# A change to a kernel

A Trainium2 kernel in raw Bass. Each change is traced through the code before it is run; then its result is given, and at the end why.

## The kernel

This version passes the check below. Parts that the changes do not touch are left out, as marked.

~~~python
from contextlib import ExitStack
import concourse.bass as bass
from concourse import mybir
F32 = mybir.dt.float32
BF16 = mybir.dt.bfloat16
I32 = mybir.dt.int32
I16 = mybir.dt.int16
ALU = mybir.AluOpType
ACT = mybir.ActivationFunctionType
AX_X = mybir.AxisListType.X
P = 128
HEADS = 8
PARTS = 3
WIN = P // PARTS
ROWS_W = WIN * PARTS
TILES = 4
ROWS = P * TILES
RING = 4
EPS = 1e-5
Z_EPS = 1e-6
CLIP = 5.0
ROUND = 1.5 * 2.0 ** 23
def graph_attention_then_sage_kernel(nc, x, src, dst, edge_attr_t, Wq, bq, Wk, bk, We, be, Wv, bv,
                                     Wl, bl, Wr, gamma, beta, out):
    N, D = x.shape
    E = src.shape[0]
    DH = D // HEADS
    KV = 2 * D
    KVQ = 3 * D
    MSG = D + HEADS
    NB = -(-(-(-E // ROWS)) // RING) * RING
    RINGS = NB // RING
    G = -(-N // ROWS)
    NT = G * TILES
    NPAD = G * ROWS
    FULL = N // P
    REST = N - FULL * P
    USED = -(-N // P)
    LASTB = NB - RING
    STRIDE = (RINGS - 2) // (G - 1)
    BPG = STRIDE * RING
    LATE = RING - 1
    QCH = NB // 4
    WHOLE = E // ROWS
    assert G % 2 == 1 and NB % 4 == 0 and QCH <= P and WHOLE > 3 * QCH and N + WIN <= NPAD and N < 2 ** 15
    assert RINGS - 2 == STRIDE * (G - 1)
    def start_of(b):
        return min(b * ROWS, E - ROWS) if isinstance(b, int) else b * ROWS
    def only_repeats(b):
        return isinstance(b, int) and repeated_partitions(b) == P
    def gathers(k, w, j):
        return w * sum(not only_repeats(b) for b in range(k, NB, RING)) + (j + 1)
    def repeated_partitions(b):
        return min(max(b * ROWS - (E - ROWS), 0), ROWS) // TILES
    kv_tab = nc.dram_tensor("kv_tab", [NPAD, KV], F32, kind="Internal").ap()
    q_tab = nc.dram_tensor("q_tab", [NPAD * PARTS, D], BF16, kind="Internal").ap()
    rel_tab = nc.dram_tensor("rel_tab", [NB, ROWS], I16, kind="Internal").ap()
    h1_tab = nc.dram_tensor("h1_tab", [NPAD, D], F32, kind="Internal").ap()
    def node_rows(table, g):
        return table[bass.ds(g * ROWS, ROWS), :].rearrange("(t p) f -> p t f", p=P)
    def edges(vec, b):
        return vec[bass.ds(start_of(b), ROWS)]
    with ExitStack() as ctx:
        def sb(name, shape, dt=F32):
            return ctx.enter_context(nc.sbuf_tensor(name, shape, dt))
        def sem(name):
            return ctx.enter_context(nc.semaphore(name))
# ... lines 68 to 91 left out
        def setup_only(columns):
            taken[0] += columns
            return h_flat[:, taken[0] - columns:taken[0]]
        rel_f = setup_only(4 * ROWS).rearrange("q (c e) -> q c e", c=4)
        dst_nat = setup_only(4 * ROWS).bitcast(I32).rearrange("q (c e) -> q c e", c=4)
        rel_nat = setup_only(2 * ROWS).bitcast(I16).rearrange("q (c e) -> q c e", c=4)
        diag_mn, diag_mx = setup_only(NB), setup_only(NB)
        base_r, span_r = setup_only(NB)[0:1, :], setup_only(NB)[0:1, :]
# ... lines 100 to 111 left out
        idx = sb("idx", [P, RING, TILES], I32)
        dst_row = sb("dst_row", [ROWS_W, RING, ROWS], I16)
        q_win = sb("q_win", [ROWS_W, RING, D], BF16)
        ea_t = sb("ea_t", [D + 1, RING, ROWS])
        sel = sb("sel", [P, 2, TILES, WIN])
        sel_t = sb("sel_t", [ROWS_W, 2, TILES, P], BF16)
# ... lines 118 to 125 left out
        normed = sb("normed", [P, 2, TILES, D])
        h_t = sb("h_t", [D + 1, 2, ROWS])
        kvq_out = sb("kvq_out", [P, 2, TILES, KVQ])
        q_out = sb("q_out", [P, 2, TILES, PARTS, D], BF16)
        q_rest = sb("q_rest", [P, 2, TILES, D])
        h_out = q_rest
        rz = sb("rz", [P, 2, TILES * HEADS])
        acc_stage = kvq_out[:, 0, :, :].rearrange("p t f -> p (t f)")[:, 0:ROWS]
        node_squares = kvq_out[:, 1, :, :].rearrange("p t f -> p (t f)")[:, 0:TILES * D].rearrange("p (t f) -> p t f", f=D)
        first_mean, mean_b, scale_b, shift_b, mean_sq = (sb(name, [P, D]) for name in (
            "first_mean", "mean_b", "scale_b", "shift_b", "mean_sq"))
        psum = ctx.enter_context(nc.psum_tensor("psum", [P, 8, 512], F32))
# ... lines 138 to 180 left out
        s_qrest = sem("s_qrest")
        s_qmid = sem("s_qmid")
        s_qlow = sem("s_qlow")
        s_kvst = [sem(f"s_kvst{k}") for k in range(2)]
        s_qst = [sem(f"s_qst{k}") for k in range(2)]
        s_e = sem("s_e")
        s_q = sem("s_q")
# ... lines 188 to 214 left out
        s_acc1 = sem("s_acc1")
        s_pass1 = sem("s_pass1")
        s_zero_ps = sem("s_zero_ps")
        s_own_ld = sem("s_own_ld")
        s_own_ps = sem("s_own_ps")
        s_own_t = sem("s_own_t")
        s_fst = sem("s_fst")
        s_own_lin = sem("s_own_lin")
        s_lin = sem("s_lin")
        s_deg_step = sem("s_deg_step")
        s_neigh = sem("s_neigh")
        s_hh = sem("s_hh")
        s_first = sem("s_first")
        s_first_step = sem("s_first_step")
        s_hc = sem("s_hc")
        s_fsq = sem("s_fsq")
        s_stat = sem("s_stat")
        s_bn_step = sem("s_bn_step")
        s_var = sem("s_var")
        s_bstd = sem("s_bstd")
        s_shift = sem("s_shift")
        s_scaled = sem("s_scaled")
        s_shifted = sem("s_shifted")
        s_o = sem("s_o")
        s_out = sem("s_out")
        CONSTS = 13
        PADDED, IOTAS, IDENTITY, ONE, ONE_ROWS, CLEARED = 1, 4, 6, 9, 13, 14
        X_FIRST, X_LOADS = 3, 4
        def passes(eng):
            eng.wait_ge(s_base, 1)
            return eng.value_load(passes_i[0:1, 0:1], min_val=1, max_val=N // WIN + 1)
        def base_of(eng, b, w):
            first = eng.value_load(base_i[0:1, bass.ds(b, 1)], min_val=0, max_val=N - 1)
            node = first + w * WIN
            return (node + (node > N) * (N - node)).with_bounds(min_val=0, max_val=N)
        def orderly(eng):
            eng.wait_ge(s_base, 1)
            return eng.value_load(orderly_i[0:1, 0:1], min_val=0, max_val=1)
        def edge_steps(eng, w, step, in_order=None, midway=(), behind=()):
            def one(b, k, j):
                step(b, k, w * NB + b, w * RINGS + j,
                     isinstance(b, int) and b == 0, isinstance(b, int) and b == NB - 1, j)
            def rings(g, i0, i1):
                with eng.Fori(i0, i1) as i:
                    j = i + (g * STRIDE + 1)
                    for k in range(RING):
                        one(j * RING + k, k, j)
            def between(stages, g):
                due = [(late, fn) for late, fn in stages if not (isinstance(g, int) and g < late)]
                if due:
                    with eng.If(in_order == 1):
                        for late, fn in due:
                            fn(g - late)
            def group_rings(g):
                if any(not (isinstance(g, int) and g < late) for late, fn in midway):
                    rings(g, 0, STRIDE // 2)
                    between(midway, g)
                    rings(g, STRIDE // 2, STRIDE)
                else:
                    rings(g, 0, STRIDE)
                between(behind, g)
            latest = max([late for late, fn in list(midway) + list(behind)], default=0)
            for k in range(RING):
                one(k, k, 0)
            for g in range(latest):
                group_rings(g)
            with eng.Fori(latest, G - 1) as g:
                group_rings(g)
            between(midway, G - 1)
            for k in range(RING):
                one(LASTB + k, k, RINGS - 1)
        def other_groups(eng, in_order, stages):
            with eng.If(in_order == 0):
                with eng.Fori(0, G - 1) as g:
                    for left, fn in stages:
                        fn(g)
                for left, fn in stages:
                    if left < 0:
                        fn(G - 1)
            most = max(left for left, fn in stages)
            if most > 0:
                for left, fn in stages:
                    if left == 0:
                        fn(G - 1)
                with eng.If(in_order == 1):
                    for g in range(G - 1 - most, G - 1):
                        for left, fn in stages:
                            if g + left >= G - 1:
                                fn(g)
            for left, fn in stages:
                if left > 0 or left == most == 0:
                    fn(G - 1)
        def added(g, turns):
            return turns * NB + 2 if turns is not None else g * BPG + (BPG + LATE + 2)
        def node_stages(eng, *stages):
            depth = max(behind for behind, fn in stages)
            start = max(2, depth + depth % 2)
            rounds = (G - start) // 2
            def apart(s):
                for behind, fn in stages:
                    if 0 <= s - behind < G:
                        fn(s - behind, (s - behind) % 2, (s - behind) // 2)
            for s in range(start):
                apart(s)
            with eng.Fori(0, rounds) as r:
                for s in (start, start + 1):
                    for behind, fn in stages:
                        fn(r * 2 + (s - behind), (s - behind) % 2, r + (s - behind) // 2)
            for s in range(start + 2 * rounds, G + depth):
                apart(s)
        def stores(k):
            return 16 * ((G + 1 - k) // 2 + 1)
        def used_rows(g, t):
            return min(max(N - g * ROWS - t * P, 0), P)
        def is_last(g):
            return isinstance(g, int) and g == G - 1
        def group(g):
            return bass.ds(g * TILES, TILES)
        block = ctx.enter_context(nc.Block())
        @block.sync
        def _(sp):
            for s, count in ((s_e, 2), (s_q, 2), (s_kq, RING), (s_kqe, 2), (s_msg, RING),
                             (s_agg, 2), (s_acc, 2), (s_agg1, RING), (s_acc1, 2), (s_sel1, 2),
                             (s_ht_ps, 2), (s_ht, 2), (s_kvq, 2), (s_kvq_out, 2), (s_qhigh, 2), (s_qrest, 2), (s_qlow, 2),
                             (s_kvst[0], 16), (s_kvst[1], 16), (s_qst[0], 16), (s_qst[1], 16),
                             (s_mt, 1), (s_hout, 1), (s_h1, 1), (s_h1st, 16),
                             (s_own_ps, 1), (s_own_t, 1), (s_own_lin, 1), (s_lin, 1), (s_hh, 1), (s_stat, 1)):
                sp.sem_inc(s, count)
            sp.dma_start(dst_nat[0:QCH, 0:3, :],
                         dst[0:3 * QCH * ROWS].rearrange("(c q e) -> q c e", c=3, e=ROWS)).then_inc(s_dst_nat, 16)
            sp.dma_start(dst_nat[0:WHOLE - 3 * QCH, 3, :],
                         dst[3 * QCH * ROWS:WHOLE * ROWS].rearrange("(q e) -> q e", e=ROWS)).then_inc(s_dst_nat, 16)
            for b in range(WHOLE, NB):
                sp.dma_start(dst_nat[b - 3 * QCH:b - 3 * QCH + 1, 3, :],
                             edges(dst, b).rearrange("(a e) -> a e", a=1)).then_inc(s_dst_nat, 16)
            tile_rows = lambda t0, t1: x[t0 * P:t1 * P, :].rearrange("(t p) f -> p t f", p=P)
            sp.dma_start(x_sb[:, 0:X_FIRST * TILES, :], tile_rows(0, X_FIRST * TILES)).then_inc(s_x_first, 16)
            row = lambda v: v.rearrange("(a d) -> a d", a=1)
            for to, of in ((wkvq[0:D, KV:KVQ], Wq), (wkvq[D:D + 1, KV:KVQ], row(bq)),
                           (wkvq[0:D, 0:D], Wk), (wkvq[0:D, D:KV], Wv), (wkvq[D:D + 1, 0:D], row(bk)),
                           (wkvq[D:D + 1, D:KV], row(bv)), (wl_in[:, :], Wl), (wr_in[:, :], Wr),
                           (we[0:D, :], We), (we[D:D + 1, :], row(be)),
                           (wr[D:D + 1, :], row(bl)), (gamma_b[:, :], row(gamma).to_broadcast([P, D])),
                           (beta_b[:, :], row(beta).to_broadcast([P, D]))):
                sp.dma_start(to, of).then_inc(s_const, 16)
            chunk = -(-(FULL - X_FIRST * TILES) // X_LOADS)
            for t0 in range(X_FIRST * TILES, FULL, chunk):
                t1 = min(t0 + chunk, FULL)
                sp.dma_start(x_sb[:, t0:t1, :], tile_rows(t0, t1)).then_inc(s_x, 16)
            sp.wait_ge(s_pool, PADDED)
            sp.dma_start(x_sb[0:REST, FULL, :], x[FULL * P:N, :]).then_inc(s_x, 16)
            sp.wait_ge(s_rel, 1)
            sp.dma_start(rel_tab.rearrange("(c q) e -> q c e", c=4), rel_nat[0:QCH, :, :]).then_inc(s_relst, 16)
            def store_kv(g, k, j):
                sp.wait_ge(s_kvq_out, g + 3)
                sp.dma_start(node_rows(kv_tab, g), kvq_out[:, k, :, 0:KV]).then_inc(s_kvst[k], 16)
            def store_q(g, k, j):
                sp.wait_ge(s_qlow, g + 3)
                sp.dma_start(q_tab[bass.ds(g * ROWS * PARTS, ROWS * PARTS), :]
                             .rearrange("(t p s) f -> p t (s f)", p=P, s=PARTS),
                             q_out[:, k, :, :, :].rearrange("p t s f -> p t (s f)")).then_inc(s_qst[k], 16)
            node_stages(sp, (0, store_kv), (1, store_q))
            with sp.Fori(0, passes(sp)) as w:
                def load(b, k, n, turn, first, last, j):
                    sp.wait_ge(s_kq, n + 1)
                    if not only_repeats(b):
                        sp.dma_start(idx[:, k, :], edges(src, b).rearrange("(p t) -> p t", t=TILES)).then_inc(s_idx[k], 16)
                    sp.wait_ge(s_msg, n + 1)
                    sp.dma_start(ea_t[0:D, k, :], edge_attr_t[:, bass.ds(start_of(b), ROWS)]).then_inc(s_ea[k], 16)
                    if first:
                        sp.wait_ge(s_relst, 16)
                        for i in range(2):
                            sp.wait_ge(s_qst[i], stores(i))
                    sp.dma_start(dst_row[:, k, :], rel_tab[bass.ds(b, 1), :]
                                 .to_broadcast([ROWS_W, ROWS])).then_inc(s_dstrow[k], 16)
                    sp.dma_start(q_win[:, k, :],
                                 q_tab[bass.ds(base_of(sp, b, w) * PARTS, ROWS_W), :]).then_inc(s_qwin[k], 16)
                edge_steps(sp, w, load)
            turns, in_order = passes(sp), orderly(sp)
            sp.wait_ge(s_msg, turns * NB + RING)
            sp.sem_inc(s_gate, 1)
            with sp.Fori(0, turns) as w:
                def load1(b, k, n, turn, first, last, j):
                    if only_repeats(b):
                        return
                    sp.wait_ge(s_agg1, n + 1)
                    sp.dma_start(idx[:, k, :], edges(src, b).rearrange("(p t) -> p t", t=TILES)).then_inc(s_idx1[k], 16)
                def load_own(g):
                    sp.wait_ge(s_h1st, 16 * (G + 1))
                    sp.wait_ge(s_own_ps, g + 1)
                    sp.sem_inc(s_gate, 1)
                    sp.dma_start(normed[:, 0, :, :], node_rows(h1_tab, g)).then_inc(s_own_ld, 16)
                edge_steps(sp, w, load1, in_order, midway=[(0, load_own)])
            other_groups(sp, in_order, [(-1, load_own)])
            def store_out(g, k, j):
                sp.wait_ge(s_o, g + 1)
                if is_last(g):
                    for t in range(TILES):
                        rows = used_rows(g, t)
                        if rows:
                            at = g * ROWS + t * P
                            sp.dma_start(out[at:at + rows, :], h_sb[0:rows, g * TILES + t, :]).then_inc(s_out, 16)
                else:
                    sp.dma_start(node_rows(out, g), h_sb[:, group(g), :]).then_inc(s_out, 16)
            node_stages(sp, (0, store_out))
            sp.wait_ge(s_out, 16 * (G - 1 + USED - (G - 1) * TILES))
        @block.gpsimd
        def _(pool):
            def made(ins, count=[0]):
                ins.then_inc(s_pool, 1)
                count[0] += 1
                pool.wait_ge(s_pool, count[0])
            made(pool.memset(x_sb[:, FULL:NT, :], 0.0))
            made(pool.iota(iota_i[:, :], pattern=[[1, WIN]], base=0, channel_multiplier=0))
            made(pool.iota(due_i, pattern=[[ROWS, G], [0, BPG]], base=0, channel_multiplier=0))
            made(pool.iota(iota_pi[:, :], pattern=[[0, 1]], base=0, channel_multiplier=1))
            made(pool.memset(ident[:, :], 0.0))
            made(pool.affine_select(out=ident[:, :], in_=ident[:, :], compare_op=ALU.not_equal, fill=1.0, base=0,
                                    pattern=[[-1, P]], channel_multiplier=1))
            made(pool.memset(ones[:, :], 1.0))
            made(pool.memset(eps[:, :], EPS))
            made(pool.memset(zero[:, :], 0.0))
            made(pool.memset(wl[:, :], 0.0))
            made(pool.memset(wl[D:D + 1, D:D + 1], 1.0))
            made(pool.memset(h_t[D:D + 1, :, :], 1.0))
            made(pool.memset(ea_t[D:D + 1, :, :], 1.0))
            made(pool.memset(acc[:, :], 0.0))
            def third_part(g, k, j):
                pool.wait_ge(s_qmid, g + 1)
                pool.sem_inc(s_gate, 1)
                pool.tensor_tensor(q_out[:, k, :, 2, :], q_rest[:, k, :, :], q_out[:, k, :, 1, :],
                                   ALU.subtract).then_inc(s_qlow, 1)
            node_stages(pool, (0, third_part))
            for k in range(2):
                pool.wait_ge(s_kvst[k], stores(k))
            with pool.Fori(0, passes(pool)) as w:
                def gather(b, k, n, turn, first, last, j):
                    if only_repeats(b):
                        return
                    pool.wait_ge(s_idx[k], gathers(k, w, j) * 16)
                    pool.sem_inc(s_gate, 1)
                    pool.wait_ge(s_msg, n + 1)
                    pool.sem_inc(s_gate, 1)
                    for t in range(TILES):
                        pool.indirect_dma_start(
                            out=kv_slot[k][:, t, :], out_offset=None, in_=kv_tab[:, :],
                            in_offset=bass.IndirectOffsetOnAxis(ap=idx[:, k, t:t + 1], axis=0)).then_inc(s_kv[k], 16)
                edge_steps(pool, w, gather)
            pool.wait_ge(s_acc0, 1)
            for k in range(RING):
                pool.memset(h1_slot[k][:, :, D:D + 1], 1.0).then_inc(s_ones_col, 1)
                pool.wait_ge(s_ones_col, k + 1)
            pool.wait_ge(s_h1st, 16 * (G + 1))
            with pool.Fori(0, passes(pool)) as w:
                def gather1(b, k, n, turn, first, last, j):
                    if only_repeats(b):
                        return
                    pool.wait_ge(s_idx1[k], gathers(k, w, j) * 16)
                    pool.sem_inc(s_gate, 1)
                    for t in range(TILES):
                        pool.indirect_dma_start(
                            out=h1_slot[k][:, t, 0:D], out_offset=None, in_=h1_tab[:, :],
                            in_offset=bass.IndirectOffsetOnAxis(ap=idx[:, k, t:t + 1], axis=0)).then_inc(s_h1g[k], 16)
                edge_steps(pool, w, gather1)
            pool.wait_ge(s_shift, 1)
            def shift(g, k, j):
                rows = h_sb[:, group(g), :]
                pool.wait_ge(s_scaled, g + 1)
                pool.sem_inc(s_gate, 1)
                pool.tensor_tensor(rows, rows, shift_b[:, :].unsqueeze(1).to_broadcast([P, TILES, D]),
                                   ALU.add).then_inc(s_shifted, 1)
            node_stages(pool, (0, shift))
        @block.tensor
        def _(pe):
# ... lines 489 to 504 left out
            def turn_normed(g, k, j):
                pe.wait_ge(s_normed, g + 1)
                pe.wait_ge(s_kvq_out, g + 1)
                for t in range(TILES):
                    mm = pe.transpose(node_banks[k][0:D, t, KVQ:KVQ + P], normed[:, k, t, :], ident[:, :])
                mm.then_inc(s_ht_ps, 1)
            def project(k, tiles):
                for t in tiles:
                    mm = pe.matmul(node_banks[k][:, t, 0:KVQ], h_t[:, k, t * P:(t + 1) * P], wkvq[:, :],
                                   start=True, stop=True)
                return mm
            def project_most(g, k, j):
                pe.wait_ge(s_ht, g + 3)
                project(k, range(TILES - 1))
            def project_last(g, k, j):
                project(k, [TILES - 1]).then_inc(s_kvq, 1)
# ... lines 521 to 523 left out
            pe.wait_ge(s_rel_out, 4)
            node_stages(pe, (3, project_most), (2, turn_normed), (3, project_last))
            pe.wait_ge(s_kvq_out, G + 2)
            turns, in_order = passes(pe), orderly(pe)
            def turn_sums(g):
                pe.wait_ge(s_mst, g + 1)
                pe.wait_ge(s_hout, g + 1)
                for t in range(TILES):
                    mm = pe.transpose(b_node[:, t * MSG:(t + 1) * MSG], acc_stage[0:MSG, t * P:(t + 1) * P],
                                      ident[0:MSG, 0:MSG])
                mm.then_inc(s_mt, 1)
            with pe.Fori(0, turns) as w:
                def aggregate(k, n):
                    pe.wait_ge(s_msg, n + 1 + RING)
                    pe.wait_ge(s_acc, n + 1)
                    for t in range(TILES):
                        mm = pe.matmul(b_agg[k % 2][0:MSG, 0:WIN], msg[:, k % 2, t, :], sel[:, k % 2, t, :],
                                       start=(t == 0), stop=(t == TILES - 1))
                    mm.then_inc(s_agg, 1)
                def step(b, k, n, turn, first, last, j):
                    edge = ea_t[:, k, :].rearrange("c (p t) -> c t p", t=TILES)
                    pe.wait_ge(s_ea[k], (turn + 1) * 16)
# ... lines 546 to 557 left out
                    if not first:
                        aggregate((k - 1) % RING, n - 1)
                    if last:
                        aggregate(k, n)
                edge_steps(pe, w, step, in_order, midway=[(1, turn_sums)])
            other_groups(pe, in_order, [(0, turn_sums)])
            def own_product(g):
                pe.wait_ge(s_own_ld, g * 16 + 16)
                pe.wait_ge(s_own_t, g + 1)
                for t in range(TILES):
                    mm = pe.transpose(b_own_t[0:D, t * P:(t + 1) * P], normed[:, 0, t, :], ident[:, :])
                mm.then_inc(s_own_ps, 1)
                pe.wait_ge(s_own_t, g + 2)
                pe.wait_ge(s_hh, g + 1)
                for t in range(TILES):
                    mm = pe.matmul(b_own[:, t * D:(t + 1) * D], h_t[:, 0, t * P:(t + 1) * P], wr[:, :],
                                   start=True, stop=True)
                mm.then_inc(s_own_lin, 1)
            def neighbour_product(g):
                pe.wait_ge(s_fst, g + 1)
                pe.wait_ge(s_hh, g + 1)
                for t in range(TILES):
                    mm = pe.matmul(b_neigh[:, t * (D + 1):(t + 1) * (D + 1)], acc_stage[0:D + 1, t * P:(t + 1) * P], wl[:, :],
                                   start=True, stop=True)
                mm.then_inc(s_lin, 1)
                if not is_last(g):
                    with pe.If(g == 0):
                        pe.wait_ge(s_hh, 2)
                        pe.matmul(b_first[:, 0:TILES * D], ones[:, :], h_sb[:, group(0), :], start=True,
                                  stop=True).then_inc(s_first, 1)
            def sum_group(g):
                pe.wait_ge(s_hc, g + 1)
                pe.wait_ge(s_fsq, g + 1)
                if is_last(g):
                    for t in range(TILES):
                        rows = used_rows(g, t)
# ... lines 594 to 607 left out
            with pe.Fori(0, turns) as w:
                def step1(b, k, n, turn, first, last, j):
                    if not only_repeats(b):
                        pe.wait_ge(s_h1g[k], gathers(k, w, j) * (16 * TILES))
                    pe.wait_ge(s_sel1, n + 3)
                    pe.wait_ge(s_acc1, n + 1)
                    for t in range(TILES):
                        mm = pe.matmul(b_agg[k % 2][0:D + 1, 0:WIN], h1_slot[k][:, t, :], sel[:, k % 2, t, :],
                                       start=(t == 0), stop=(t == TILES - 1))
                    mm.then_inc(s_agg1, 1)
# ... lines 618 to 620 left out
        def _(act):
            def deviation(k):
                return nc.scalar.activation(node_sq[:, k, :], node_sq[:, k, :], ACT.Sqrt, bias=eps[:, 0:1], scale=1.0 / D)
            act.wait_ge(s_const, 16 * CONSTS)
            nc.scalar.mul(wkvq[:, KV:KVQ], wkvq[:, KV:KVQ], float(DH) ** -0.5).then_inc(s_wq, 1)
            act.wait_ge(s_rel_t, 1)
            for c in range(4):
                nc.scalar.copy(dst_rel0[:, c * QCH:(c + 1) * QCH, :].rearrange("p q t -> p t q"),
                               bank[4 + c][:, 0:TILES * QCH].rearrange("p (t q) -> p t q", t=TILES)).then_inc(s_rel_out, 1)
            act.wait_ge(s_pool, ONE)
            def root(g, k, j):
                act.wait_ge(s_sqsum, g + 1)
                deviation(k).then_inc(s_std, 1)
            def rows_out(g, k, j):
                act.wait_ge(s_kvq, g + 3)
                act.wait_ge(s_kvst[k], (j + 1) * 16)
                act.wait_ge(s_qrest, g + 1)
                nc.scalar.copy(kvq_out[:, k, :, :], node_banks[k][:, :, 0:KVQ]).then_inc(s_kvq_out, 1)
            def square(g, k, j):
                act.wait_ge(s_cent, g + 1)
                nc.scalar.activation(squares[:, k, :, :], centred[:, k, :, :], ACT.Square).then_inc(s_sq, 1)
            def cut_off(g, k, j):
                act.wait_ge(s_ht_ps, g + 3)
                act.wait_ge(s_kvq, g + 1)
                nc.scalar.activation(h_t[0:D, k, :].rearrange("f (t p) -> f t p", p=P),
                                     node_banks[k][0:D, :, KVQ:KVQ + P], ACT.Relu).then_inc(s_ht, 1)
            def second_part(g, k, j):
                act.wait_ge(s_qrest, g + 3)
                nc.scalar.copy(q_out[:, k, :, 1, :], q_rest[:, k, :, :]).then_inc(s_qmid, 1)
            node_stages(act, (2, cut_off), (1, root), (3, rows_out), (0, square), (4, second_part))
            turns, in_order = passes(act), orderly(act)
            def stage_sums(g, turns=None):
                columns = acc[:, bass.ds(g * ROWS, ROWS)]
                act.wait_ge(s_acc, added(g, turns))
                act.wait_ge(s_mt, g + 1)
                act.sem_inc(s_gate, 1)
                nc.scalar.copy(acc_stage[0:MSG, :], columns).then_inc(s_mst, 1)
                act.wait_ge(s_mst, g + 1)
                act.sem_inc(s_gate, 1)
                nc.scalar.copy(columns, zero[0:MSG, :].to_broadcast([MSG, ROWS])).then_inc(s_clear, 1)
            def normalise(g):
                act.wait_ge(s_msq_step, g * 2 + 2)
                deviation(0).then_inc(s_mstd, 1)
                act.wait_ge(s_mrstd, g + 1)
                act.wait_ge(s_h1st, g * 16 + 16)
                for t in range(TILES):
                    made = nc.scalar.activation(normed[:, 0, t, :], centred[:, 0, t, :], ACT.Relu, scale=node_r[:, 0, t:t + 1])
                made.then_inc(s_h1, 1)
                act.wait_ge(s_h1, g + 2)
                nc.scalar.dma_start(node_rows(h1_tab, g), normed[:, 0, :, :]).then_inc(s_h1st, 16)
            with act.Fori(0, turns) as w:
                def step(b, k, n, turn, first, last, j):
                    act.wait_ge(s_clip, n + 1)
                    act.wait_ge(s_agg, n + 1)
                    nc.scalar.activation(msg[:, k % 2, :, D:MSG], score[:, :].rearrange("p (t h) -> p t h", h=HEADS),
                                         ACT.Exp).then_inc(s_exp, 1)
                edge_steps(act, w, step, in_order, midway=[(2, normalise)], behind=[(0, stage_sums)])
            other_groups(act, in_order, [(0, lambda g: stage_sums(g, turns)), (1, normalise)])
            def own_transposed(g):
                act.wait_ge(s_own_ps, g + 2)
                act.wait_ge(s_own_lin, g + 1)
                nc.scalar.copy(h_t[0:D, 0, :], b_own_t[0:D, :]).then_inc(s_own_t, 1)
            def stage_and_square(g, turns=None):
                act.wait_ge(s_acc1, added(g, turns))
                act.wait_ge(s_lin, g + 1)
                act.sem_inc(s_gate, 1)
                nc.scalar.copy(acc_stage[0:D + 1, :], acc[0:D + 1, bass.ds(g * ROWS, ROWS)]).then_inc(s_fst, 1)
                act.wait_ge(s_hc, g + 1)
                act.wait_ge(s_stat, g + 1)
                act.sem_inc(s_gate, 1)
                nc.scalar.activation(node_squares, h_sb[:, group(g), :], ACT.Square).then_inc(s_fsq, 1)
            with act.Fori(0, turns) as w:
                edge_steps(act, w, lambda b, k, n, turn, first, last, j: None, in_order,
                           midway=[(0, own_transposed)], behind=[(0, stage_and_square)])
            other_groups(act, in_order, [(-1, own_transposed), (0, lambda g: stage_and_square(g, turns))])
# ... lines 696 to 698 left out
        def _(dve):
            def per_node(v):
                return v.unsqueeze(2).to_broadcast([P, TILES, D])
            def per_feature(v):
                return v.unsqueeze(1).to_broadcast([P, TILES, D])
            def counted(s_step, before):
                count = [0]
                def step(ins):
                    count[0] += 1
                    ins.then_inc(s_step, 1)
                    dve.wait_ge(s_step, before + count[0])
                return step
            def spread(rows, k, own_step, done):
                own_step(nc.vector.reduce_sum(node_sum[:, k, :], rows, AX_X))
                dve.sem_inc(s_gate, 1)
                nc.vector.scalar_tensor_tensor(out=centred[:, k, :, :], in0=per_node(node_sum[:, k, :]), scalar=-1.0 / D,
                                               in1=rows, op0=ALU.mult, op1=ALU.add).then_inc(done, 1)
            step = counted(s_win_step, 0)
            dve.wait_ge(s_dst_nat, 16 * (2 + NB - WHOLE))
            step(nc.vector.tensor_reduce(col_mn[0:QCH, :], dst_nat[0:QCH, :, :], AX_X, ALU.min))
            step(nc.vector.tensor_reduce(col_mx[0:QCH, :], dst_nat[0:QCH, :, :], AX_X, ALU.max))
            dve.wait_ge(s_pool, IDENTITY)
            for c in range(4):
# ... lines 722 to 724 left out
            for c in range(4):
                nc.vector.tensor_scalar(rel_f[0:QCH, c, :], dst_nat[0:QCH, c, :], col_mn[0:QCH, c:c + 1],
                                        None, ALU.subtract).then_inc(s_rel_f, 1)
            dve.wait_ge(s_rel_f, 4)
            nc.vector.tensor_copy(rel_nat[0:QCH, :, :], rel_f[0:QCH, :, :]).then_inc(s_rel, 1)
            step(nc.vector.tensor_copy(iota_p, iota_pi))
            step(nc.vector.tensor_scalar(third, iota_p, (PARTS - 1) / 2.0, 1.0 / PARTS, ALU.subtract, ALU.mult))
            step(nc.vector.tensor_scalar(third, third, ROUND, None, ALU.add))
            step(nc.vector.tensor_scalar(row_node[:, :], third, ROUND, -float(WIN), ALU.subtract, ALU.add))
            nc.vector.tensor_copy(iota_w[:, :], iota_i[:, :])
            dve.wait_ge(s_bc, 1)
            step(nc.vector.tensor_copy(base_r, bank[2][0:1, 0:NB]))
            step(nc.vector.tensor_tensor(span_r, bank[3][0:1, 0:NB], base_r, ALU.subtract))
            step(nc.vector.tensor_reduce(span_m, span_r, AX_X, ALU.max))
            step(nc.vector.tensor_scalar(span_m, span_m, (WIN - 1) / 2.0, 1.0 / WIN, ALU.subtract, ALU.mult))
            step(nc.vector.tensor_scalar(span_m, span_m, ROUND, None, ALU.add))
            step(nc.vector.tensor_scalar(span_m, span_m, ROUND, 1.0, ALU.subtract, ALU.add))
            step(nc.vector.tensor_copy(passes_i[0:1, :], span_m))
            step(nc.vector.tensor_tensor(early[:, LATE:NB], due_i[:, 0:NB - LATE], base_r[:, LATE:NB], ALU.is_gt))
            step(nc.vector.tensor_reduce(early_m, early[:, LATE:NB], AX_X, ALU.max))
            step(nc.vector.tensor_tensor(early_m, early_m, span_m, ALU.add))
            nc.vector.tensor_scalar(orderly_i[0:1, :], early_m, 1.0, None, ALU.is_equal)
# ... lines 747 to 750 left out
            nc.vector.tensor_copy(wr[0:D, :], bank[0][0:D, P:P + D]).then_inc(s_wt_sb, 1)
            def sum_squares(g, k, j):
                dve.wait_ge(s_sq, g + 1)
                nc.vector.reduce_sum(node_sq[:, k, :], squares[:, k, :, :], AX_X).then_inc(s_sqsum, 1)
            def sum_features(g, k, j):
                if isinstance(g, int) and g == 0:
                    dve.wait_ge(s_x_first, 16)
                if isinstance(g, int) and g == X_FIRST:
                    dve.wait_ge(s_x, 16 * (X_LOADS + 1))
                nc.vector.reduce_sum(node_sum[:, k, :], x_sb[:, group(g), :], AX_X).then_inc(s_sum_step, 1)
            def centre(g, k, j):
                dve.wait_ge(s_sum_step, g + 1)
                dve.sem_inc(s_gate, 1)
                nc.vector.scalar_tensor_tensor(out=centred[:, k, :, :], in0=per_node(node_sum[:, k, :]), scalar=-1.0 / D,
                                               in1=x_sb[:, group(g), :], op0=ALU.mult, op1=ALU.add).then_inc(s_cent, 1)
            def factors_of(g, k, j):
                dve.wait_ge(s_std, g + 1)
                nc.vector.reciprocal(node_r[:, k, :], node_sq[:, k, :]).then_inc(s_rstd_step, 1)
            def scale(g, k, j):
                dve.wait_ge(s_rstd_step, g + 1)
                dve.wait_ge(s_ht_ps, g + 1)
                nc.vector.tensor_tensor(normed[:, k, :, :], centred[:, k, :, :], per_node(node_r[:, k, :]),
                                        ALU.mult).then_inc(s_normed, 1)
            def first_of_q(g, k, j):
                dve.wait_ge(s_kvq_out, g + 3)
                dve.wait_ge(s_qst[k], (j + 1) * 16)
                dve.sem_inc(s_gate, 1)
                nc.vector.tensor_copy(q_out[:, k, :, 0, :], kvq_out[:, k, :, KV:KVQ]).then_inc(s_qhigh, 1)
            def rest_of_q(g, k, j):
                dve.wait_ge(s_qhigh, g + 3)
                dve.wait_ge(s_qlow, g + 1)
                nc.vector.tensor_tensor(q_rest[:, k, :, :], kvq_out[:, k, :, KV:KVQ], q_out[:, k, :, 0, :],
                                        ALU.subtract).then_inc(s_qrest, 1)
            node_stages(dve, (2, scale), (0, sum_features), (1, sum_squares), (0, centre), (4, first_of_q), (1, factors_of), (4, rest_of_q))
            dve.wait_ge(s_rel_out, 4)
            step = counted(s_place_step, 0)
            for b in range(WHOLE, NB):
                rep = repeated_partitions(b)
                if rep:
                    step(nc.vector.memset(dst_rel0[0:rep, b, :], -1.0 - WIN))
            def place_windows():
                return nc.vector.tensor_scalar(dst_rel[:, :, :], dst_rel0[:, :, :], float(WIN), None, ALU.add)
            step(place_windows())
            def move_windows(done, w, turned):
                nc.vector.tensor_scalar(dst_rel[:, :, :], dst_rel[:, :, :], float(WIN), None,
                                        ALU.subtract).then_inc(done, 1)
                if turned:
                    nc.vector.tensor_scalar(row_node[:, :], row_node[:, :], float(WIN), None, ALU.add).then_inc(done, 1)
                dve.wait_ge(done, (w + 1) * (2 if turned else 1))
            def select(b, k):
                return nc.vector.tensor_tensor(
                    sel[:, k % 2, :, :], iota_w[:, :].unsqueeze(1).to_broadcast([P, TILES, WIN]),
                    dst_rel[:, bass.ds(b, 1), :].rearrange("p a t -> p (a t)").unsqueeze(2).to_broadcast([P, TILES, WIN]),
                    ALU.is_equal)
            def add_sums(b, k, w, n, rows, s_from, credit, s_done):
                at = acc[0:rows, bass.ds(base_of(dve, b, w), WIN)]
                dve.wait_ge(s_from, n + 1 + credit)
                dve.wait_ge(s_done, n + 2)
                dve.sem_inc(s_gate, 1)
                nc.vector.tensor_tensor(at, at, b_agg[k % 2][0:rows, 0:WIN], ALU.add).then_inc(s_done, 1)
            dve.wait_ge(s_pool, CLEARED)
            turns, in_order = passes(dve), orderly(dve)
# ... lines 813 to 826 left out
            def centre1(g):
                rows = x_sb[:, group(g), :]
                dve.wait_ge(s_res, g + 1)
                dve.wait_ge(s_h1, g + 1)
                dve.sem_inc(s_gate, 1)
                spread(rows, 0, counted(s_msum_step, g), s_mcent)
                dve.wait_ge(s_mcent, g + 1)
                own_step = counted(s_msq_step, g * 2)
                own_step(nc.vector.tensor_tensor(node_squares, centred[:, 0, :, :], centred[:, 0, :, :], ALU.mult))
                nc.vector.reduce_sum(node_sq[:, 0, :], node_squares, AX_X).then_inc(s_msq_step, 1)
            def factors(g):
                dve.wait_ge(s_mstd, g + 1)
                nc.vector.reciprocal(node_r[:, 0, :], node_sq[:, 0, :]).then_inc(s_mrstd, 1)
            with dve.Fori(0, turns) as w:
                move_windows(s_pass, w, True)
                def select_t(b, k, n, turn):
                    dve.wait_ge(s_dstrow[k], (turn + 1) * 16)
                    dve.wait_ge(s_q, n + 1)
                    nc.vector.tensor_scalar(sel_t[:, k % 2, :, :], dst_row[:, k, :].rearrange("w (p t) -> w t p", t=TILES),
                                            row_node[0:ROWS_W, 0:1], None, ALU.is_equal).then_inc(s_sel_t, 1)
                def step(b, k, n, turn, first, last, j):
                    if first:
                        select_t(b, k, n, turn)
# ... lines 850 to 854 left out
                    nc.vector.tensor_tensor(p3, kv_slot[k][:, :, 0:D], b_q[k % 2][:, 0:TILES * D]
                                            .rearrange("p (t f) -> p t f", f=D), ALU.mult).then_inc(s_kq, 1)
                    if not last:
                        select_t(b + 1, (k + 1) % RING, n + 1, turn + (k + 1) // RING)
                    dve.wait_ge(s_e, n + 3)
# ... lines 860 to 868 left out
                    dve.wait_ge(s_dot, n + 1)
                    nc.vector.tensor_scalar(score[:, :], score[:, :], -CLIP, CLIP, ALU.max, ALU.min).then_inc(s_clip, 1)
                    dve.wait_ge(s_exp, n + 1)
                    nc.vector.tensor_tensor(heads(msg[:, k % 2, :, 0:D]), heads(kv_slot[k][:, :, D:KV]),
                                            msg[:, k % 2, :, D:MSG].unsqueeze(3).to_broadcast([P, TILES, HEADS, DH]),
                                            ALU.mult).then_inc(s_msg, 1)
                    if last:
                        add_sums(b, k, w, n, MSG, s_agg, 2, s_acc)
                edge_steps(dve, w, step, in_order, midway=[(1, add_means), (2, factors)], behind=[(1, centre1)])
# ... lines 878 to 880 left out
            def second_layer(g):
# ... lines 882 to 884 left out
                dve.wait_ge(s_lin, g + 2)
                own_step(nc.vector.tensor_scalar(node_sum[:, 0, :].unsqueeze(2), products[:, :, D:D + 1], 1.0, None, ALU.max))
                own_step(nc.vector.reciprocal(node_r[:, 0, :], node_sum[:, 0, :]))
                nc.vector.tensor_tensor(centred[:, 0, :, :], products[:, :, 0:D], per_node(node_r[:, 0, :]),
# ... lines 889 to 891 left out
                nc.vector.tensor_tensor(rows, b_own[:, 0:TILES * D].rearrange("p (t f) -> p t f", f=D), centred[:, 0, :, :],
                                        ALU.add).then_inc(s_hh, 1)
                if not is_last(g):
                    with dve.If(g == 0):
                        first_step = counted(s_first_step, 0)
                        dve.wait_ge(s_first, 1)
                        first_step(nc.vector.reduce_sum(first_mean[:, :], over_tiles(b_first), AX_X))
                        first_step(nc.vector.tensor_scalar(first_mean[:, :], first_mean[:, :], 1.0 / ROWS, None, ALU.mult))
                dve.wait_ge(s_hh, g + 2)
                dve.sem_inc(s_gate, 1)
                nc.vector.tensor_tensor(rows, rows, per_feature(first_mean[:, :]), ALU.subtract).then_inc(s_hc, 1)
            def over_tiles(sums):
                return sums[:, 0:TILES * D].rearrange("p (t f) -> p f t", f=D)
            nc.vector.memset(b_sum[:, 0:TILES * D], 0.0)
            nc.vector.memset(b_sum_sq[:, 0:TILES * D], 0.0).then_inc(s_zero_ps, 1)
            dve.wait_ge(s_clear, G)
            with dve.Fori(0, turns) as w:
                move_windows(s_pass1, w, False)
                def step1(b, k, n, turn, first, last, j):
                    dve.wait_ge(s_agg1, n + 3)
                    dve.sem_inc(s_gate, 1)
                    select(b, k).then_inc(s_sel1, 1)
                    if not first:
                        add_sums(b - 1, (k - 1) % RING, w, n - 1, D + 1, s_agg1, RING, s_acc1)
                    if last:
                        add_sums(b, k, w, n, D + 1, s_agg1, RING, s_acc1)
                edge_steps(dve, w, step1, in_order, behind=[(0, second_layer)])
# ... lines 919 to 925 left out
            nc.vector.scalar_tensor_tensor(out=scale_b[:, :], in0=scale_b[:, :], scalar=1.0 / N, in1=mean_sq[:, :],
                                           op0=ALU.mult, op1=ALU.subtract).then_inc(s_var, 1)
            dve.wait_ge(s_const, 16 * CONSTS)
            dve.wait_ge(s_bstd, 1)
            step(nc.vector.reciprocal(scale_b[:, :], scale_b[:, :]))
            step(nc.vector.tensor_tensor(scale_b[:, :], scale_b[:, :], gamma_b[:, :], ALU.mult))
            step(nc.vector.tensor_tensor(mean_b[:, :], mean_b[:, :], scale_b[:, :], ALU.mult))
            nc.vector.tensor_tensor(shift_b[:, :], beta_b[:, :], mean_b[:, :], ALU.subtract).then_inc(s_shift, 1)
            def scale_h(g, k, j):
                rows = h_sb[:, group(g), :]
                nc.vector.tensor_tensor(rows, rows, per_feature(scale_b[:, :]), ALU.mult).then_inc(s_scaled, 1)
            def finish(g, k, j):
                rows = h_sb[:, group(g), :]
                dve.wait_ge(s_shifted, g + 1)
                dve.sem_inc(s_gate, 1)
                nc.vector.scalar_tensor_tensor(out=rows, in0=rows, scalar=0.0, in1=x_sb[:, group(g), :],
                                               op0=ALU.max, op1=ALU.add).then_inc(s_o, 1)
            node_stages(dve, (0, scale_h), (2, finish))
_INS = ['x', 'src', 'dst', 'edge_attr_96', 'L0_gnn_Wq', 'L0_gnn_bq', 'L0_gnn_Wk', 'L0_gnn_bk', 'L0_gnn_We', 'L0_gnn_be',
        'L0_gnn_Wv', 'L0_gnn_bv', 'L1_gnn_Wl', 'L1_gnn_bl', 'L1_gnn_Wr', 'L1_gnn_gamma', 'L1_gnn_beta']
def kernel(**inputs):
# ... lines 947 to 952 left out
    for name in _INS:
# ... lines 954 to 956 left out
        args.append(nc.dram_tensor(f"in_{name}_dram", a.shape, _mybir.dt.from_np(a.dtype), kind="ExternalInput").ap())
    out = nc.dram_tensor("out_0_dram", arrays["in_x_dram"].shape, _mybir.dt.float32, kind="ExternalOutput").ap()
    graph_attention_then_sage_kernel(nc, *args, out)
    r = _run(nc, [arrays], core_ids=[0])
    return r.results[0]["out_0_dram"]
~~~

## The check

Each version is built for the chip and then run in the instruction-level simulator with its race detector on. The run must end, and the outputs must be finite and agree with the reference within bounds. A version can fail by a data race, a semaphore race, a deadlock, NaN or inf, wrong values, a read of memory that it has not written, or a refusal by the build. The simulator fills memory that was never written with NaN and refuses most reads of bytes that still belong to an earlier tile.

## Change 1, to the kernel above

~~~diff
--- before.py
+++ after.py
@@ -239,7 +239,7 @@
         s_out = sem("s_out")
         CONSTS = 13
         PADDED, IOTAS, IDENTITY, ONE, ONE_ROWS, CLEARED = 1, 4, 6, 9, 13, 14
-        X_FIRST, X_LOADS = 3, 4
+        X_FIRST, X_LOADS = 7, 4
         def passes(eng):
             eng.wait_ge(s_base, 1)
             return eng.value_load(passes_i[0:1, 0:1], min_val=1, max_val=N // WIN + 1)
@@ -306,9 +306,9 @@
                     fn(G - 1)
         def added(g, turns):
             return turns * NB + 2 if turns is not None else g * BPG + (BPG + LATE + 2)
-        def node_stages(eng, *stages):
+        def node_stages(eng, *stages, peel=2):
             depth = max(behind for behind, fn in stages)
-            start = max(2, depth + depth % 2)
+            start = max(peel, depth + depth % 2)
             rounds = (G - start) // 2
             def apart(s):
                 for behind, fn in stages:
@@ -368,12 +368,7 @@
             def store_kv(g, k, j):
                 sp.wait_ge(s_kvq_out, g + 3)
                 sp.dma_start(node_rows(kv_tab, g), kvq_out[:, k, :, 0:KV]).then_inc(s_kvst[k], 16)
-            def store_q(g, k, j):
-                sp.wait_ge(s_qlow, g + 3)
-                sp.dma_start(q_tab[bass.ds(g * ROWS * PARTS, ROWS * PARTS), :]
-                             .rearrange("(t p s) f -> p t (s f)", p=P, s=PARTS),
-                             q_out[:, k, :, :, :].rearrange("p t s f -> p t (s f)")).then_inc(s_qst[k], 16)
-            node_stages(sp, (0, store_kv), (1, store_q))
+            node_stages(sp, (0, store_kv))
             with sp.Fori(0, passes(sp)) as w:
                 def load(b, k, n, turn, first, last, j):
                     sp.wait_ge(s_kq, n + 1)
@@ -440,6 +435,8 @@
             made(pool.memset(ea_t[D:D + 1, :, :], 1.0))
             made(pool.memset(acc[:, :], 0.0))
             def third_part(g, k, j):
+                if is_last(g):
+                    return
                 pool.wait_ge(s_qmid, g + 1)
                 pool.sem_inc(s_gate, 1)
                 pool.tensor_tensor(q_out[:, k, :, 2, :], q_rest[:, k, :, :], q_out[:, k, :, 1, :],
@@ -647,7 +644,12 @@
             def second_part(g, k, j):
                 act.wait_ge(s_qrest, g + 3)
                 nc.scalar.copy(q_out[:, k, :, 1, :], q_rest[:, k, :, :]).then_inc(s_qmid, 1)
-            node_stages(act, (2, cut_off), (1, root), (3, rows_out), (0, square), (4, second_part))
+            def store_q(g, k, j):
+                act.wait_ge(s_qlow, g + 3)
+                nc.scalar.dma_start(q_tab[bass.ds(g * ROWS * PARTS, ROWS * PARTS), :]
+                                    .rearrange("(t p s) f -> p t (s f)", p=P, s=PARTS),
+                                    q_out[:, k, :, :, :].rearrange("p t s f -> p t (s f)")).then_inc(s_qst[k], 16)
+            node_stages(act, (2, cut_off), (1, root), (3, rows_out), (5, store_q), (0, square), (4, second_part))
             turns, in_order = passes(act), orderly(act)
             def stage_sums(g, turns=None):
                 columns = acc[:, bass.ds(g * ROWS, ROWS)]
@@ -781,7 +783,12 @@
                 dve.wait_ge(s_qlow, g + 1)
                 nc.vector.tensor_tensor(q_rest[:, k, :, :], kvq_out[:, k, :, KV:KVQ], q_out[:, k, :, 0, :],
                                         ALU.subtract).then_inc(s_qrest, 1)
-            node_stages(dve, (2, scale), (0, sum_features), (1, sum_squares), (0, centre), (4, first_of_q), (1, factors_of), (4, rest_of_q))
+            node_stages(dve, (2, scale), (0, sum_features), (1, sum_squares), (0, centre), (4, first_of_q), (1, factors_of), (4, rest_of_q),
+                        peel=X_FIRST + 1)
+            last, k = G - 1, (G - 1) % 2
+            dve.wait_ge(s_qmid, last + 1)
+            nc.vector.tensor_tensor(q_out[:, k, :, 2, :], q_rest[:, k, :, :], q_out[:, k, :, 1, :],
+                                    ALU.subtract).then_inc(s_qlow, 1)
             dve.wait_ge(s_rel_out, 4)
             step = counted(s_place_step, 0)
             for b in range(WHOLE, NB):
~~~

### Trace

1. The diff in order.
 - `X_FIRST` goes from 3 to 7: the size of the first `x_sb` load, the chunks counted on `s_x`, and the group at which `sum_features` waits for `s_x`.
 - `node_stages` gets a keyword `peel` (default 2) for `start`.
 - SP loses `store_q`, with its wait on `s_qlow` and its increments of `s_qst`.
 - Pool's `third_part` returns early for the last group.
 - ACT gains `store_q` at depth 5, listed between `rows_out` and `square`.
 - DVE passes `peel=X_FIRST + 1` and, after its stages, does the last group's subtract into `q_out[:, 0, :, 2, :]`, raising `s_qlow`.

2. Loads. The first load covers tiles 0 to 27, groups 0 to 6. `sum_features(0)` waits `s_x_first` at 16; groups 1 to 6 follow on the same queue. The wait for the rest sits under `isinstance(g, int) and g == X_FIRST`. Is g = 7 still a Python integer? On DVE depth is 4, `start = max(8, 4)` = 8, so `for s in range(start): apart(s)` covers s = 0..7, and `sum_features` runs at offset 0. At s = 7 it meets g = 7 and waits `16 * (X_LOADS + 1)` = 80. The dynamic trips start at g = 8. The peel closes this.

3. Does 80 still arrive? The rest load gives 16, so four chunks are needed from M = FULL - 28. `chunk` is ceil(M/4); four chunks result for every M of 10 or more (M = 10: chunk 3, starts 28, 31, 34, 37). M of 9, 6 or 5 would give three. N is not printed. `setup_only` takes at least 2048 + 2048 + 1024 columns plus 4·NB from `h_flat`, whose definition is left out; if it is the flat view of `h_sb`, as the name suggests, it has NT·D columns. The transposes limit D to 128, so NT is then above 40 and FULL above 37; with NB in the hundreds it is well above. No printed line shows a small M.

4. Peel parity. 8 is even, so k = (s-behind)%2 and j = r + (s-behind)//2 hold in the loop. With G = 21 as an example: rounds 6, s = 8..19 dynamic, 20..24 apart. ACT: depth 5, start 6, rounds 7, s = 6..19, then 20..25; `store_q` in the loop has s = 6: g = 2r+1, k = 1; s = 7: g = 2r+2, k = 0. Correct slots. Pool: start 2, G odd, so the remainder is s = G-1 alone, an integer; `is_last` fires there exactly once, and register g never matches.

5. `s_qlow` count. SP adds 2, Pool adds G-1, DVE adds 1: G+2 in all. `store_q(G-1)` waits g + 3 = G+2, met only by everything. `store_q(G-2)` waits G+1. Could DVE's increment stand in for Pool's `third_part(G-2)`? DVE first waits `s_qmid` at G, thus `second_part(G-1)`, which ACT issues at s = G+3. In that same s, `store_q(G-2)` comes earlier in the tuple, so ACT has already passed `s_qlow` >= G+1 from 2 + (G-1) Pool increments. The DVE increment therefore follows both Pool's last increment and that wait. `rest_of_q(G-1)` waits G, earlier on DVE itself. No exchange of increments is possible.

6. `s_qst` count. SP still puts 16 in each; ACT's DMA adds 16 per store. `first_of_q(0)` needs 16, and the store of group 0 depends on that very operation, so the DMA cannot supply it early. `first_of_q(2)` needs 32: the initial 16 and all of store 0. The Trainium skill's DMA page says that only the full 16 means the data landed and that two DMAs in flight on one semaphore mix their counts; the store of g+2 is issued only after `first_of_q(g+2)` saw store g complete, so one is in flight per k. SP's `stores(0)` = 16((G+1)/2+1) and `stores(1)` = 16(G//2+1) match the totals.

7. Deadlock across ACT and DVE? `first_of_q(g)` at DVE s = g+4 now needs `store_q(g-2)`, which ACT issues at s = g+3. Ahead of it there:
 - `cut_off(g+1)`, needing DVE `scale(g+1)` at s = g+3.
 - `root(g+2)`, needing `sum_squares(g+2)` at s = g+3.
 - `rows_out(g)`, needing PE's `project` after `cut_off(g)` and `s_qrest` >= g+1, which is `rest_of_q(g-2)` at DVE s = g+2.
 - Its own `s_qlow` >= g+1, Pool after `second_part(g-2)` at ACT s = g+2.
 None needs DVE s = g+4. The last store, ACT s = G+4, needs the DVE subtract, which needs `second_part(G-1)` at ACT s = G+3, which needs `rest_of_q(G-1)`, earlier on DVE. The chain ends.

8. New subtract's bytes. k = (G-1)%2 = 0. `q_rest[:, 0]` comes from `rest_of_q(G-1)`, whose completion ACT saw through `s_qrest` before `second_part`, which wrote `q_out[:, 0, :, 1, :]`; `s_qmid` >= G orders both before the subtract. The old third of slot 0 was last written by `third_part(G-3)`, covered by `s_qlow` >= G, and read by the store of G-3, covered by `first_of_q(G-1)`'s wait on `s_qst[0]`. Operands are SBUF, same partitions, fp32 and bf16 in, bf16 out: the input dtypes are those `rest_of_q` mixes, on an engine that may write bf16 to SBUF. ACT's DMA copies bf16 to bf16; the Trainium skill lists casts and accumulates as GpSimd-only cases, so an ACT-issued plain copy is allowed.

9. What the removed waits held back. SP no longer waits for the last `s_qlow` before the first `idx` and `ea_t` loads. Those are separate tensors; `ea_t[0:D]` does not share bytes with Pool's memset of row D. `dst_row` and `q_win` still come after the first-trip waits on `s_relst` and both `s_qst`, so q_tab is whole before it is read.

10. Pool may reach `gather` before the last thirds are done. Does it overwrite something live? `kv_slot` is in left-out lines, before `kvq_out` and `q_out` are allocated, so it cannot view them. Were it a view of an earlier stage buffer, Pool still waits `s_kvst` for every group; store G-1 follows `rows_out(G-1)`, `project`, `cut_off`, `turn_normed` and `scale(G-1)`, which end the reads of `squares`, `centred` and `normed`.

11. PE can start edge products earlier, since `s_ea` fills earlier. It still waits `s_kvq_out` at G+2, after ACT's last reads of the node banks; the late q work is SBUF only. That closes any bank conflict there.

12. `h_out = q_rest` is reused by `add_means` (partly left out). Pool's last read, group G-2, precedes `store_q(G-2)`, hence `s_qst`, hence `s_dstrow`, which `select_t` awaits on DVE. DVE's own read comes earlier in its queue and its completion feeds the final store. The names `last` and `k` in the DVE body are shadowed by the parameters of the printed step functions.

13. Weighing: no fault found on the printed lines. The riskiest new access is the two-engine increment of `s_qlow`, closed by `store_q` standing before `second_part` in ACT's tuple together with `dve.wait_ge(s_qmid, last + 1)`. The remaining doubt is the chunk count at the unseen N. A pass is forecast.

Verdict before the run: it passes the check (chance of passing: 87 in 100).

### Result

The version passed the check.

## Why change 1 passed

A near version failed with a semaphore race:

~~~text
SemaphoreRace: The program ends on core 0 but no engine of the core is ordered after these semaphore increments. Wait for each on core 0 before the program ends (a plain Pool drain also waits for Pool's own DMAs):
  semaphore $102 s_x: SP (I-106) (incremented it to 80)
~~~

From that version to this one:

~~~diff
--- before.py
+++ after.py
@@ -240,5 +240,5 @@
         CONSTS = 13
         PADDED, IOTAS, IDENTITY, ONE, ONE_ROWS, CLEARED = 1, 4, 6, 9, 13, 14
-        X_FIRST, X_LOADS = 8, 4
+        X_FIRST, X_LOADS = 7, 4
         def passes(eng):
             eng.wait_ge(s_base, 1)
@@ -307,7 +307,7 @@
         def added(g, turns):
             return turns * NB + 2 if turns is not None else g * BPG + (BPG + LATE + 2)
-        def node_stages(eng, *stages):
+        def node_stages(eng, *stages, peel=2):
             depth = max(behind for behind, fn in stages)
-            start = max(2, depth + depth % 2)
+            start = max(peel, depth + depth % 2)
             rounds = (G - start) // 2
             def apart(s):
@@ -784,5 +784,6 @@
                 nc.vector.tensor_tensor(q_rest[:, k, :, :], kvq_out[:, k, :, KV:KVQ], q_out[:, k, :, 0, :],
                                         ALU.subtract).then_inc(s_qrest, 1)
-            node_stages(dve, (2, scale), (0, sum_features), (1, sum_squares), (0, centre), (4, first_of_q), (1, factors_of), (4, rest_of_q))
+            node_stages(dve, (2, scale), (0, sum_features), (1, sum_squares), (0, centre), (4, first_of_q), (1, factors_of), (4, rest_of_q),
+                        peel=X_FIRST + 1)
             last, k = G - 1, (G - 1) % 2
             dve.wait_ge(s_qmid, last + 1)
~~~

The change could most easily have broken at the only printed wait on `s_x`. `sum_features` emits it when the kernel is built, under `isinstance(g, int) and g == X_FIRST`. Inside `eng.Fori(0, rounds)` the group is a register expression, so that test is false and no wait is built.

The near version set `X_FIRST` to 8 but left `start = max(2, depth + depth % 2)`, which is 4 for DVE with depth 4. Groups 0 to 3 were integers. After the loop `sum_features` meets only G-1 as an integer, because G is odd. Group 8 fell in the loop, so the wait for `16 * (X_LOADS + 1)` = 80 vanished. The message reports exactly this: SP's increment of `s_x` to 80, with no engine ordered after it at the end. It names only the semaphore.

Here `peel=X_FIRST + 1` gives `start` = 8, so `apart` runs s = 0 to 7 and meets group 7 as an integer. The first load covers groups 0 to 6, so the wait stands just before the first read beyond it. The slot numbers `(s - behind) % 2` are right for any `start`, since the loop adds the even number `r * 2` to `s - behind`. The passing kernel was protected by `X_FIRST` = 3, below its start of 4.

The deciding rules are the code's build-time test and the message's rule on increments left unordered at the end.

The trace in hindsight. The forecast was right. Step 2 decided it: DVE's start is 8, so group 7 is still a Python integer and the wait for 80 is built. Step 4 gives a wrong reason: k and j hold in the loop for an odd `start` too, because g is `r * 2 + (s - behind)`, so the evenness of 8 is not what secures them. Step 3 guessed that `h_flat` is the view of `h_sb`, since its definition is left out; the pass settles that 80 is reached with 7. Step 10 placed `kv_slot` "before `kvq_out` and `q_out` are allocated", which no printed line shows; its definition is left out. The pass raises no conflict there in the simulator. Steps 5 to 8 recount correctly: `s_qlow` totals 2 + (G-1) + 1 = G+2. Step 12 touches `add_means`, which is partly left out. Nothing was run on a chip.

To carry over. When a wait is emitted only for a particular integer loop index, and a change moves that index, check that the iteration is still unrolled in Python rather than inside a runtime loop.
